# A change to a kernel

A Trainium2 kernel in raw Bass. Each change is traced through the code before it is run; then its result is given, and at the end why.

## The inputs

The reference program's inputs, by name, type and shape:

~~~text
x: float32 [128, 32, 512]
cond_128: float32 [128, 128]
fside_S_0: float32 [32]
L0_cond_W0: float32 [128, 128]
L0_cond_b0: float32 [128]
L0_cond_W1: float32 [128, 128]
L0_cond_b1: float32 [128]
L0_cond_W2: float32 [128, 8]
L0_cond_b2: float32 [8]
L0_cond_weight: float32 [8, 32, 32, 1]
L0_cond_bias_k: float32 [8, 32]
L0_ffn_A: float32 [4, 16, 512]
L0_ffn_B: float32 [4, 512, 16]
L0_ffn_Wr: float32 [4, 512]
L1_cond_weight: float32 [32, 8, 9]
L1_cond_c_weight: float32 [32, 128]
L1_ffn_w_gate: float32 [1376, 512]
L1_ffn_w_up: float32 [1376, 512]
L1_ffn_w_down: float32 [512, 1376]
~~~

## The kernel

This version passes the check below. Parts that the changes do not touch are left out, as marked.

~~~python
from contextlib import ExitStack
import numpy as np
import concourse.bass as bass
from concourse import mybir
ALU = mybir.AluOpType
ACT = mybir.ActivationFunctionType
AX = mybir.AxisListType
F32 = mybir.dt.float32
F16 = mybir.dt.float16
I32 = mybir.dt.int32
U16 = mybir.dt.uint16
RMAX = bass.bass_isa.ReduceOp.max
ds = bass.ds
P = 128
BATCH, CHAN, H = 128, 32, 512
TOK = BATCH * CHAN
TILES = TOK // P
# ... lines 18 to 20 left out
SUP = 4
KTAP, PAD = 9, 4
KUP = 64.0
KT = H // P
EXP_N, TOPK, RANK, MIX_K = 4, 2, 16, 8
ER = EXP_N * RANK
AWN = ER + EXP_N
SCALE = 16.0 / 4.0
INNER = 1376
MT = -(-INNER // P)
# ... lines 31 to 33 left out
CHUNKS = TOK // NC
HALF = TOK // 2
SPILLED = 5
DC, DT = 256, 2
DCHUNKS = TOK // DC
CH = MT * DC
BLK = 32
# ... lines 41 to 54 left out
    before = np.broadcast_to((j < e).astype(np.float32).reshape(1, -1), (P, EXP_N * EXP_N))
    after = np.broadcast_to((j > e).astype(np.float32).reshape(1, -1), (P, EXP_N * EXP_N))
# ... lines 57 to 61 left out
PE_AT = {n: i + 1 for i, n in enumerate(PE_SETUP)}
EV_AT = {n: i + 1 for i, n in enumerate(EV_SETUP)}
def pick1(ap, i):
    if isinstance(i, int):
        return ap[:, i]
    one = ap[:, ds(i, 1)]
    return one.rearrange("p a b -> p (a b)") if len(one.shape) == 3 else one.rearrange("p a b c -> p (a b) c")
class Chain:
    def __init__(self, eng, sem):
        self.eng, self.sem, self.base, self.n = eng, sem, 0, 0
# ... lines 72 to 85 left out
    def end(self, start, count, per):
        assert self.n == per, (self.n, per)
        self.base, self.n = start + count * per, 0
def build(nc, a, out):
    with ExitStack() as ctx:
        def sb(name, shape, dt):
            return ctx.enter_context(nc.sbuf_tensor("sb_" + name, shape, dt))
        def sem(name):
            return ctx.enter_context(nc.semaphore(name))
        def dram(name, shape):
            return nc.dram_tensor(name, shape, F32, kind="Internal").ap()
        KB = 1024
        WT = 8 * INNER_P * 2
        O_A, O_B, O_WG, O_WU = 0, 64 * KB, 128 * KB, 128 * KB + WT
# ... lines 100 to 117 left out
        xT = at(O_B, [8, TOK], F16)
# ... lines 119 to 123 left out
        OWN = [slice(0, P // 2), slice(P // 2, P)]
# ... lines 125 to 166 left out
        w2 = at(o + 3072, [1, MIX_K], F32)[:, 0]
        b2 = at(o + 3104, [1, MIX_K], F32)[:, 0]
        b01 = at(o + 3136, [1, 2], F32)[:, 0]
        side = at(o + 3144, [1, 1], F32)[:, 0]
        smx = at(o + 3148, [1, 4], F32)[:, 0]
        expv = at(o + 3164, [1, MIX_K], F32)[:, 0]
        att = at(o + 3196, [1, MIX_K], F32)[:, 0]
        biask = at(o + 3228, [1, CHAN], F32)[:, 0]
        attT = at(o + 3356, [1, P], F32)[:, 0]
        cw = at(o + 3868, [1, P], F32)[:, 0]
        cwT = at(o + 4380, [1, CHAN], F32)[:, 0]
        attexp = at(o + 4508, [TILES, MIX_K], F32)
        aw = at(o + 6144, [1, H], F32)[:, 0]
        bnat = at(o + 8192, [4, ER], F32)
        mixnat = at(o + 9216, [2, P], F32)
        def prep_buffers(region, o):
            return (view(region, o, [2, H], F32), view(region, o + 4 * KB, [2, H], F32),
                    view(region, o + 8 * KB, [2, 8 * P], F16), view(region, o + 12 * KB, [8, NB], F32))
        prep_a, prep_b = prep_buffers(wd_region, 0), prep_buffers(arena, O_A + 48 * KB)
        wbd = view(wd_region, 13 * KB, [2, KTAP, P // 2], F16)
        wdnat = at(O_A + 16 * KB, [KT, INNER], F32)
        xq = at(O_WU, [1, SUP * H], U16)[:, 0]
        xv = at(O_WU + 4 * KB, [2, SUP * H], F32)
        xhl = view(wd_region, 0, [2, 2, SUP * H], F16)
        gbuf = at(O_A, [2, TOK], F32)
        ubuf = at(O_A, [2, TOK], F32)
        graw = at(O_A + 32 * KB, [2, HALF], F32)
        gq = at(O_A + 48 * KB, [1, HALF], U16)[:, 0]
        sq = at(O_A + 52 * KB, [1, HALF], U16)[:, 0]
        sig = at(O_A + 56 * KB, [1, HALF], F32)[:, 0]
        nv = at(O_WG, [2, HALF], F32)
        R_OFF = O_B
        R_END = R_OFF + (MT - SPILLED) * TOK * 4
# ... lines 200 to 205 stand in the diff
        qu = at(O_A + 40 * KB, [2, HALF], U16)
        vg = at(O_A + 48 * KB, [1, HALF], F32)[:, 0]
        vu = (at(O_A + 56 * KB, [1, HALF], F32)[:, 0], at(R_END, [1, HALF], F32)[:, 0])
        assert R_END + HALF * 4 <= O_WU + WT
        o = O_A
        pd = at(o, [2, SPILLED * DC], F32)
        o += 2 * SPILLED * DC * 4
        qd = at(o, [1, CH], U16)[:, 0]
        o += CH * 2
        vd = at(o, [1, CH], F32)[:, 0]
        o += CH * 4
        hd = at(o, [2, 2 * CH], F16)
        o += 2 * CH * 4
        ob = at(o, [2, DT * H], F32)
        o += 2 * DT * H * 4
        otmp = at(o, [2, H], F32)
        o += 2 * H * 4
        assert o <= R_OFF
        x1b = at(R_END, [2, DT * H], F32)
        assert R_END + 2 * DT * H * 4 <= O_WU + WT
        cst = sb("cst", [P, C_END], F32)
        id16 = sb("id16", [P, P], F16)
        ones = sb("ones", [P, P], F32)
        ctxcol = sb("ctxcol", [P, TILES], F32)
        gS = sb("gS", [P, MT], F32)
        uS = sb("uS", [P, MT], F32)
        dS = sb("dS", [P, KT], F32)
        dR = sb("dR", [P, KT], F32)
        rS = sb("rS", [P, 2, 1], F32)
        rowv = sb("rowv", [P, H], F32)
        dgS = sb("dgS", [P, P], F32)
        st_hi = sb("st_hi", [P, 2 * MT], F32)
        st_lo = sb("st_lo", [P, 2 * MT], F32)
        st = sb("st", [P, 5, 2], F32)
        red = sb("red", [P, 5, 2], F32)
        rg = sb("rg", [P, 5, 16], F32)
        vm = sb("vm", [P, 4], F32)
        vmq = sb("vmq", [P, 2], U16)
        st2 = sb("st2", [P, 2], F32)
        ident = cst[:, C_ID:C_ID + P]
        bank = [ctx.enter_context(nc.psum_tensor(f"bank{i}", [P, 512], F32)) for i in range(8)]
        X, G, S, U, O = range(5)
        SC, INV, ZP, NSC, NINV, NZP = 0, 1, 2, 3, 4, 12
        def par(which, col):
# ... lines 250 to 257 stand in the diff
        s_wdn = sem("down_rows_loaded")
        s_pe = sem("setup_pe")
        s_ev = sem("setup_evacuated")
        s_act = sem("setup_act")
        s_wbd = sem("conv_weights_split")
        s_hi0 = sem("x1_high")
        s_lo0 = sem("x1_low")
        s_zero = sem("zeroed")
        s_none = sem("carries_waits")
        dch = sem("vector_steps")
        pch = sem("pool_steps")
        s_xin = sem("xin_loaded")
        s_xres = sem("xres_loaded")
        s_bd = sem("mix_ready")
        s_y0 = sem("y0_done")
        s_y0e = sem("y0_evacuated")
        s_ze = sem("z_evacuated")
        s_d4 = sem("logits_shifted")
        s_exp = sem("gates_exp")
        s_gm = sem("gated_mid")
        s_gt = sem("gated_mid_turned")
        s_gte = sem("gated_mid_copied")
        s_dl = sem("delta_done")
        s_x1 = sem("x1_ready")
        s_x1o = sem("x1_stored")
        s_cv = sem("conv_done")
        s_cve = sem("conv_evacuated")
        wn_in = [sem(f"wn_loaded{i}") for i in range(2)]
        wn_used = [sem(f"wn_used{i}") for i in range(2)]
        hl_ready = [sem(f"w_split{i}") for i in range(2)]
        hl_turned = [sem(f"w_turned{i}") for i in range(2)]
        wt_copied = [sem(f"w_copied{i}") for i in range(2)]
        s_mixn = sem("setup_loaded_pool")
        s_z1 = sem("z_tile_done")
        s_dg = sem("diagonal_ready")
        s_row = sem("row_scales_done")
        s_ob = sem("out_ready")
        s_st = sem("stats_ready")
        s_red = sem("range_reduced")
        s_par = sem("range_known")
        s_vm = sem("largest_gate")
        s_vma = sem("largest_gate_act")
        xq_q = sem("x_quantised")
        xq_v = sem("x_integer")
        xq_hi = sem("x_high")
        xq_lo = sem("x_low")
        xq_t = sem("x_turned")
        xq_ed = sem("x_turned_copied_dve")
        xq_ea = sem("x_turned_copied_act")
        g_mm = sem("gate_mm")
        g_ev = sem("gate_evacuated")
        g_st = [sem(f"gate_stored{i}") for i in range(2)]
        g_rd = sem("gate_reduced")
        u_mm = sem("up_mm")
        u_ev = sem("up_evacuated")
        u_st = [sem(f"up_stored{i}") for i in range(2)]
        u_rd = sem("up_reduced")
        s_gin = [sem(f"gate_loaded{i}") for i in range(2)]
        s_gq = sem("gate_quantised")
        s_nv = sem("gate_integer")
        s_sig = sem("sigmoid_done")
        s_sq = sem("sigmoid_quantised")
        s_pr = sem("gated_ready")
        s_pst = [sem(f"gated_stored{i}") for i in range(2)]
        s_p9 = sem("late_gate_product_loaded")
        s_pin = [sem(f"product_inputs_loaded{i}") for i in range(2)]
        s_q2g = sem("product_gate_quantised")
        s_q2u = sem("product_up_quantised")
        s_vg2 = sem("product_gate_integer")
        s_vu2 = sem("product_up_integer")
        s_po = sem("product_ready")
        s_pos = [sem(f"product_stored{i}") for i in range(2)]
        s_din = [sem(f"down_input_loaded{i}") for i in range(2)]
        s_dq = sem("down_quantised")
        s_dv = sem("down_integer")
        s_dhi = sem("down_high")
        s_dlo = sem("down_low")
        s_dmm = sem("down_mm")
        s_dev = sem("down_evacuated")
# ... lines 337 to 342 stand in the diff
        GATED_AFTER = 3
        TURN_AFTER = {t: 2 * (GROUPS - 1) + k for k, t in enumerate((0, 1, 2, 3, 5))}
        assert max(TURN_AFTER.values()) == MT - 1
        UNIT_AFTER = {5: 0, 7: 1}
        LAST_UNIT_AFTER = {2: 0, 4: 1}
        def settle_wait(eng, *waits):
            for s, v in waits:
                eng.wait_ge(s, v)
            eng.sem_inc(s_none, 1)
        MIX_STEPS = 14
        def mix(eng, E, pc, g):
            def part(k, dst, lo=0, n=P):
                rep = attrep[lo:lo + n, g * GT:(g + 1) * GT, k] if isinstance(g, int) else \
                    attrep[lo:lo + n, ds(g * GT, GT), k]
                s_ = [n, GT, CHAN]
                return E.tensor_tensor(dst, mixT[lo:lo + n, k].unsqueeze(1).broadcast_to(s_),
                                       rep.unsqueeze(2).broadcast_to(s_), ALU.mult)
            acc = mixacc[:, 0].rearrange("p (t o) -> p t o", t=GT)
            tmp = [mixtmp[:, j].rearrange("p (t o) -> p t o", t=GT) for j in range(2)]
            pc(part(0, acc))
            for k in range(1, MIX_K):
                pc.then(part(k, tmp[k % 2]))
                if k < MIX_K - 1:
                    pc(E.tensor_tensor(acc, acc, tmp[k % 2], ALU.add))
            pc.settle()
            if not isinstance(g, int):
                eng.wait_ge(s_y0, g * GT)
            for b in range(BPT):
                r = slice(CHAN * b, CHAN * (b + 1))
                E.tensor_tensor(mixbd[r, :, r], acc[r], tmp[(MIX_K - 1) % 2][r], ALU.add).then_inc(s_bd, 1)
            eng.wait_ge(s_bd, g * BPT + BPT)
        block = ctx.enter_context(nc.Block())
        @block.sync
        def _(sp):
# ... lines 377 to 401 left out
            with sp.Fori(0, GROUPS - 1) as g:
# ... lines 403 to 409 left out
                for s in range(2):
                    settle_wait(sp, (wn_used[s], g + 2))
# ... lines 412 to 422 left out
            for s in range(2):
                sp.sem_inc(g_st[s], 16)
            def load_units(m):
                settle_wait(sp, (wn_used[0], m + U0 + 1))
                sp.dma_start(wn[:, 0], wu_v[ds(m * P, P), :]).then_inc(wn_in[0], 16)
                settle_wait(sp, (wn_used[1], m + U1 + 1))
                sp.dma_start(wn3[:, 1], wd_v[:, :, ds(m * P, P)]).then_inc(wn_in[1], 16)
            def load_last_units():
                sp.wait_ge(wn_used[0], MT - 1 + U0 + 1)
                sp.dma_start(wn[0:LAST, 0], wu_v[(MT - 1) * P:INNER, :]).then_inc(wn_in[0], 16)
                sp.wait_ge(wn_used[1], MT - 1 + U1 + 1)
                sp.dma_start(wn3[:, 1, :, 0:LAST], wd_v[:, :, (MT - 1) * P:INNER]).then_inc(wn_in[1], 16)
            gd_v, ud_v, sd_v, od_v = (t.rearrange("m p t -> p m t") for t in (gd, ud, sd, od))
            def store_gate(m, slot):
                sp.wait_ge(g_ev, (m + 1) * CHUNKS + 4)
                sp.dma_start(pick1(gd_v, m), gbuf[:, slot]).then_inc(g_st[slot], 16)
            load_units(0)
            store_gate(0, 0)
            with sp.Fori(0, (MT - 3) // 2) as i:
                for s in range(2):
                    load_units(i * 2 + s + 1)
                    store_gate(i * 2 + s + 1, 1 - s)
            load_units(MT - 2)
            store_gate(MT - 2, 1)
            load_last_units()
            store_gate(MT - 1, 0)
            def load_gate(m, half):
                sp.wait_ge(s_gq, m * 2 + half - 1)
                sp.dma_start(graw[:, half], pick1(gd_v, m)[:, half * HALF:(half + 1) * HALF])\
                    .then_inc(s_gin[half], 16)
            def store_gated(m, half):
                settle_wait(sp, (s_pr, m * 2 + half + 1))
                sp.dma_start(pick1(sd_v, m)[:, half * HALF:(half + 1) * HALF], nv[:, half]).then_inc(s_pst[half], 16)
# ... lines 456 to 466 stand in the diff
                sp.wait_ge(g_st[s], 16 + 16 * N_SLOT[s])
                sp.sem_inc(u_st[1 - s], 16)
                sp.sem_inc(s_pst[s], 16)
            for half in range(2):
                sp.dma_start(graw[:, half], gd_v[:, 0, half * HALF:(half + 1) * HALF]).then_inc(s_gin[half], 16)
            load_gate(1, 0)
            store_gated(0, 0)
            store_up(0, 0)
# ... lines 475 to 511 stand in the diff
            def load_chunk(c, slot):
                src = od_v[:, :, c * DC:(c + 1) * DC] if isinstance(c, int) else od_v[:, :, ds(c * DC, DC)]
                sp.dma_start(pd[:, slot].rearrange("p (m t) -> p m t", m=SPILLED), src).then_inc(s_din[slot], 16)
            def load_x1(c, slot):
                sp.dma_start(x1b[:, slot].rearrange("p (i h) -> p i h", i=DT), rows_of(rows, c))\
                    .then_inc(s_x1i[slot], 16)
            def store_out(c, slot):
                settle_wait(sp, (s_ob, c * DT + DT))
                sp.dma_start(rows_of(out_v, c), ob[:, slot].rearrange("p (i h) -> p i h", i=DT))\
                    .then_inc(s_out[slot], 16)
            sp.wait_ge(s_pos[0], 16 + 16 * SPILLED)
            sp.wait_ge(s_pos[1], 16 + 16 * SPILLED)
            sp.wait_ge(s_q2u, 2 * MT)
            for c in range(2):
                load_chunk(c, c)
            sp.wait_ge(s_par, 5)
            for c in range(2):
                sp.sem_inc(s_out[c], 16)
                load_x1(c, c)
            with sp.Fori(0, (DCHUNKS - 2) // 2) as i:
                for s in range(2):
                    settle_wait(sp, (s_dq, i * 4 + s * 2 + 1))
                    load_chunk(i * 2 + s + 2, s)
                    store_out(i * 2 + s, s)
                    load_x1(i * 2 + s + 2, s)
            for c in (DCHUNKS - 2, DCHUNKS - 1):
                store_out(c, c % 2)
            for s in range(2):
                sp.wait_ge(s_out[s], 16 + 16 * (DCHUNKS // 2))
        @block.vector
        def _(dve):
            ch = Chain(dve, dch)
            V = nc.vector
# ... lines 545 to 560 left out
            dve.sem_inc(u_rd, 2)
# ... lines 562 to 609 left out
            def prep(buffers, u, slot, norm, clear=False, factor=None):
# ... lines 611 to 621 left out
                last = V.tensor_tensor(wi.rearrange("p (b k) -> p b k", k=BLK),
                                       w.rearrange("p (b k) -> p b k", k=BLK), b(wsc[:, 2]), ALU.mult)
                if clear:
                    ch.then(last)
                    pad = wn[LAST:P, 0] if slot == 0 else wn[:, 1].rearrange("p (t i) -> p t i", t=KT)[:, :, LAST:P]
                    last = V.memset(pad, 0.0)
                last.then_inc(wn_used[slot], 1)
                dve.wait_ge(wn_used[slot], u + 2)
                ch(V.tensor_scalar(wi, wi, MAGIC, MAGIC, ALU.add, ALU.subtract))
                if norm is not None:
                    ch.then(V.tensor_reduce(wsc[:, 4, 0:1], wsc[:, 1], AX.X, ALU.max))
                    power_of_two(wsc[:, 4, 1:2], wsc[:, 4, 0:1])
                    if factor is None:
# ... lines 635 to 661 left out
            def z_out(g):
                for h in range(2):
                    rows = aggb[:, 0, h * SUP + g * GT:h * SUP + g * GT + SUP] if isinstance(g, int) else \
# ... lines 665 to 703 left out
            def add_delta(g):
# ... lines 705 to 708 left out
                for s in range(2):
                    settle_wait(dve, (s_hi0, g * 4 + s * 2 + 2))
# ... lines 711 to 715 left out
            def y_range(g, part):
                lo, hi = PARTS[part]
                dve.wait_ge(s_cve, g * GT + hi + 2)
                v = y1[:, g * GT + lo:g * GT + hi] if isinstance(g, int) else y1[:, ds(g * GT + lo, hi - lo)]
                col = g * len(PARTS) + part
                col = slice(col, col + 1) if isinstance(g, int) else ds(col, 1)
# ... lines 722 to 729 left out
            with dve.Fori(0, GROUPS - 1) as g:
# ... lines 731 to 738 left out
            ch.end(start, GROUPS - 1, PER)
# ... lines 740 to 746 left out
            def known_range(which, n, k=None):
# ... lines 748 to 756 left out
                ch.then(V.tensor_scalar(r, red[:, which, :], 0.0, 1.0 if k is None else k, ALU.max, ALU.mult))
# ... lines 758 to 766 left out
                if k is not None:
# ... lines 768 to 774 left out
            def x_integer(c, s):
                dve.wait_ge(xq_q, c + 1)
                dve.wait_ge(xq_hi, c + 1)
                if not (isinstance(c, int) and c < 2):
# ... lines 779 to 784 left out
            def x_copy(c):
                for t in range(3):
                    dve.wait_ge(xq_t, c * SUP + t + 1 + 2 * SUP)
                    tile = c * SUP + t
                    dst = xT[:, :, tile * P:(tile + 1) * P] if isinstance(c, int) else xT[:, :, ds(tile * P, P)]
# ... lines 790 to 796 left out
            with dve.Fori(0, (CHUNKS - 2) // 2) as i:
# ... lines 798 to 805 left out
            def raw_range(m, half, buf, slot, ev, rd):
                dve.wait_ge(ev, m * CHUNKS + (half + 1) * CHUNKS // 2 + 4)
                col = m * 2 + half
                col = slice(col, col + 1) if isinstance(m, int) else ds(col, 1)
                v = buf[:, slot, half * HALF:(half + 1) * HALF]
                ch(V.tensor_reduce(st_hi[:, col], v, AX.X, ALU.max))
                last = V.tensor_reduce(st_lo[:, col], v, AX.X, ALU.min)
                if half == 0:
                    ch(last)
                else:
                    last.then_inc(rd, 1)
            def gate_range(m, slot):
                for half in range(2):
                    raw_range(m, half, gbuf, slot, g_ev, g_rd)
            def units(m, clear=False):
                prep(prep_b, m + U0, 0, uS[:, m:m + 1] if isinstance(m, int) else uS[:, ds(m, 1)], clear,
                     factor=par(X, SC))
                prep(prep_b, m + U1, 1, None, clear)
            gate_range(0, 0)
            start = ch.start()
            PER = 2 * (PREP_G + PREP_D + 3)
            with dve.Fori(0, (MT - 3) // 2) as i:
                ch.iteration(start, i, PER)
                for s in range(2):
                    units(i * 2 + s)
                    gate_range(i * 2 + s + 1, 1 - s)
            ch.end(start, (MT - 3) // 2, PER)
            units(MT - 3)
            gate_range(MT - 2, 1)
            units(MT - 2, clear=True)
            units(MT - 1)
            gate_range(MT - 1, 0)
            dve.wait_ge(g_rd, 2 + MT)
            known_range(G, 2 * MT)
            dve.sem_inc(s_par, 1)
            dve.wait_ge(s_vma, 1)
            V.tensor_scalar(vm[:, 0:1], vmq[:, 0:1], -1.0, par(G, ZP), ALU.mult, ALU.add).then_inc(s_vm, 1)
            dve.wait_ge(s_vma, 2)
# ... lines 844 to 874 stand in the diff
            def product(k, half, dst):
                n = k * 2 + half
                dve.wait_ge(s_q2g, n + 1)
                dve.wait_ge(s_po, n + 2)
                V.tensor_scalar(vg, qg[:, half], par(S, ZP), None, ALU.subtract).then_inc(s_vg2, 1)
                settle_wait(dve, (s_vg2, n + 1), (s_vu2, n + 1))
                V.tensor_tensor_reduce(dst, vg, vu[half], 1.0, st2[:, 1:2], ALU.mult, ALU.max,
                                       st2[:, 1:2]).then_inc(s_po, 1)
                dve.wait_ge(s_po, n + 3)
                col = slice(n, n + 1) if isinstance(n, int) else ds(n, 1)
                ch.then(V.tensor_reduce(st_lo[:, col], dst, AX.X, ALU.min))
            def keep(m, half):
                return pick1(kept, m - SPILLED)[:, half * HALF:(half + 1) * HALF]
            for k in range(2):
                for half in range(2):
                    product(k, half, keep(MT - 1 - k, half))
            start = ch.start()
            with dve.Fori(0, SPILLED) as m:
                ch.iteration(start, m, 2)
                for half in range(2):
                    settle_wait(dve, (s_pos[half], m * 16 + 16))
                    product(m + 2, half, prod[:, half])
            ch.end(start, SPILLED, 2)
            for half in range(2):
                dve.wait_ge(s_pos[half], 16 + 16 * SPILLED)
            for m in range(SPILLED, MT - 2):
                for half in range(2):
                    product(m + 2, half, keep(m, half))
            ch.then(V.tensor_tensor(vm[:, 3:4], par(S, SC), par(U, SC), ALU.mult))
            ch(V.tensor_reduce(st[:, O, 1:2], st_lo[:, 0:2 * MT], AX.X, ALU.min, negate=True))
            ch(V.tensor_scalar(st[:, O, 0:1], st2[:, 1:2], 1.0, None, ALU.mult))
            known_range(O, 0, k=vm[:, 3:4])
            dve.sem_inc(s_par, 1)
            def d_integer(c, s):
                settle_wait(dve, (s_dq, c * 2 + 2))
# ... lines 910 to 921 left out
            def d_room(pair, s):
                dve.wait_ge(s_x1i[s], pair * 16 + 16)
                dve.wait_ge(s_out[s], pair * 16 + 16)
# ... lines 925 to 931 left out
            with dve.Fori(0, (DCHUNKS - 2) // 2) as i:
# ... lines 933 to 942 left out
        def _(act):
# ... lines 944 to 955 left out
            act.sem_inc(u_ev, 4)
# ... lines 957 to 967 left out
            def copy_weights(u, slot, dst):
                settle_wait(act, (hl_turned[slot], u + 2))
                A.activation(dst, bank[4 + slot][:, :].bitcast(F16).rearrange("p (a b) -> p a b", a=8), ACT.Copy)\
                    .then_inc(wt_copied[slot], 1)
            def y0_out(g, between=None):
                for t in range(GT):
# ... lines 974 to 977 left out
                    if between is not None and t in (1, 3):
# ... lines 979 to 991 left out
            def conv_out(g, t):
                settle_wait(act, (s_cv, g * GT + t + 1))
                tile = g * GT + t
                bias = ctxcol[:, tile:tile + 1] if isinstance(g, int) else ctxcol[:, ds(tile, 1)]
                A.activation(pick1(y1, tile), bank[t % 2][:, :], ACT.Identity, bias=bias, scale=1.0 / KUP)\
# ... lines 997 to 1001 left out
            with act.Fori(0, GROUPS - 1) as g:
# ... lines 1003 to 1016 left out
            for t in range(GT):
                conv_out(GROUPS - 1, t)
                m = TURN_AFTER.get(t)
                if m is not None:
                    copy_weights(m // 2, m % 2, wgT[:, :, m * P:(m + 1) * P])
            def x_quant(c):
                settle_wait(act, (xq_v, c + 1))
                v = y1[:, c * SUP:(c + 1) * SUP] if isinstance(c, int) else y1[:, ds(c * SUP, SUP)]
# ... lines 1025 to 1030 left out
            def x_copy(c):
                settle_wait(act, (xq_t, c * SUP + SUP + 2 * SUP))
                tile = c * SUP + SUP - 1
                dst = xT[:, :, tile * P:(tile + 1) * P] if isinstance(c, int) else xT[:, :, ds(tile * P, P)]
                A.activation(dst, bank[7][:, :].bitcast(F16).rearrange("p (a b) -> p a b", a=8), ACT.Copy)\
                    .then_inc(xq_ea, 1)
            def first_gate_out(c, s):
                settle_wait(act, (g_mm, c + 1))
                dst = gbuf[:, 0, c * NC:(c + 1) * NC] if isinstance(c, int) else gbuf[:, 0, ds(c * NC, NC)]
# ... lines 1040 to 1050 left out
            with act.Fori(0, (CHUNKS - 4) // 2) as i:
# ... lines 1052 to 1060 left out
            x_copy(CHUNKS - 1)
            for c in range(CHUNKS - 3, CHUNKS):
                first_gate_out(c, c % 2)
            def raw_out(pair, m, slot, c, buf, place, mm, ev, rd, stored, scale):
                if c == 0:
                    act.wait_ge(stored[slot], pair * 16 + 16)
                    act.wait_ge(rd, m + 1)
                settle_wait(act, (mm, m * CHUNKS + c + 1))
                col = scale[:, m:m + 1] if isinstance(m, int) else scale[:, ds(m, 1)]
                A.activation(buf[:, place, c * NC:(c + 1) * NC], bank[c % 4][:, :], ACT.Copy, scale=col)\
                    .then_inc(ev, 1)
            def copy_unit(m, slot):
                if slot == 0:
                    copy_weights(m + U0, 0, wuT[:, :, m * P:(m + 1) * P] if isinstance(m, int) else
                                 wuT[:, :, ds(m * P, P)])
                else:
                    copy_weights(m + U1, 1, wdT8[:, m] if isinstance(m, int) else
                                 wdT8[:, ds(m, 1)].rearrange("p a b c -> p (a b) c"))
            def gate_step(pair, slot):
                m = pair * 2 + slot
                for c in range(CHUNKS):
                    raw_out(pair, m, slot, c, gbuf, slot, g_mm, g_ev, g_rd, g_st, gS)
                    if c in UNIT_AFTER:
                        copy_unit(m - 1, UNIT_AFTER[c])
            with act.Fori(0, (MT - 1) // 2) as i:
                gate_step(i, 1)
                gate_step(i + 1, 0)
            def gate_quant(m, half):
                n = m * 2 + half
                act.wait_ge(s_gin[half], m * 16 + 16)
                act.wait_ge(s_nv, n + 1)
                A.activation(gq, graw[:, half], ACT.Identity, bias=par(G, ZP), scale=par(G, INV)).then_inc(s_gq, 1)
            def gate_sigmoid(m, half):
                n = m * 2 + half
# ... lines 1095 to 1105 stand in the diff
                            act.wait_ge(s_par, 2)
                            A.activation(vmq[:, 0:1], par(G, 5), ACT.Identity, bias=par(G, ZP), scale=par(G, INV))\
                                .then_inc(s_vma, 1)
                            act.wait_ge(s_vm, 1)
                            A.activation(vm[:, 1:2], vm[:, 0:1], ACT.Sigmoid, scale=par(G, NSC)).then_inc(s_vma, 1)
                            for s in range(2):
                                act.wait_ge(g_st[s], 16 + 16 * N_SLOT[s])
                    elif c == 1:
                        gate_quant(m - 1, 1)
                    elif c == 3:
                        gate_sigmoid(m - 1, 1)
                    if c == 5:
                        gate_quant(m, 0)
                    if c == 7:
# ... lines 1120 to 1130 stand in the diff
                A.activation(qg[:, half], gate, ACT.Identity, bias=par(S, ZP), scale=par(S, NINV)).then_inc(s_q2g, 1)
                A.activation(qu[:, half], up, ACT.Identity, bias=par(U, ZP), scale=par(U, INV)).then_inc(s_q2u, 1)
                settle_wait(act, (s_q2u, n + 1))
                A.activation(vu[half], qu[:, half], ACT.Identity, bias=par(U, NZP)).then_inc(s_vu2, 1)
            act.wait_ge(s_par, 4)
            for half in range(2):
                factors(0, half, nv[:, half], ubuf[:, 1, half * HALF:(half + 1) * HALF])
# ... lines 1138 to 1147 stand in the diff
                    c = i * 2 + s
                    act.wait_ge(s_din[s], i * 16 + 16)
                    act.wait_ge(s_dv, c + 1)
                    A.activation(qd[:, 0:SPILLED * DC], pd[:, s], ACT.Identity, bias=par(O, ZP), scale=par(O, INV))\
                        .then_inc(s_dq, 1)
                    A.activation(qd[:, SPILLED * DC:].rearrange("p (m t) -> p m t", t=DC), kept[:, :, ds(c * DC, DC)],
                                 ACT.Identity, bias=par(O, ZP), scale=par(O, INV)).then_inc(s_dq, 1)
                    act.wait_ge(s_dv, c + 2)
                    act.wait_ge(s_dmm, c * DT + DT)
                    A.activation(hd[:, s, 0:CH], vd, ACT.Copy).then_inc(s_dhi, 1)
        @block.gpsimd
        def _(pool):
            G_ = nc.gpsimd
            pc = Chain(pool, pch)
            def load(dst, src, signal):
                pool.dma_start(dst, src).then_inc(signal, 16)
            load(cw[0:CHAN, :], a["L1_cond_c_weight"], s_mixn)
            mix_v = a["L0_cond_weight"].rearrange("k o i a -> (k o) (i a)").rearrange("(t p) i -> p t i", p=P)
            for j in range(BPT):
                load(mixnat[:, :, CHAN * j:CHAN * (j + 1)], mix_v, s_mixn)
                load(side[CHAN * j:CHAN * (j + 1), :], a["fside_S_0"].rearrange("(p a) -> p a", a=1), s_mixn)
            pool.wait_ge(s_bd, BPT)
            start = pc.start()
            with pool.Fori(0, GROUPS - 1) as i:
                pc.iteration(start, i, MIX_STEPS)
                mix(pool, G_, pc, i + 1)
            pc.end(start, GROUPS - 1, MIX_STEPS)
            for which in (X, G, S, U, O):
                pool.wait_ge(s_st, which + 1)
                G_.partition_all_reduce(red[:, which, :], st[:, which, :], P, RMAX).then_inc(s_red, 1)
        @block.tensor
        def _(pe):
            T = nc.tensor
            for s in range(2):
# ... lines 1182 to 1190 left out
            for t in range(KT):
                last = T.transpose(bank[1][:, t * AWN:(t + 1) * AWN], aw[0:AWN, t * P:(t + 1) * P],
                                   cst[0:AWN, C_ID:C_ID + AWN])
            last.then_inc(s_pe, 1)
            for t in range(4):
                last = T.transpose(bank[2][0:ER, t * P:(t + 1) * P], bnat[:, t], ident)
            last.then_inc(s_pe, 1)
            for t in range(2):
                last = T.transpose(bank[3][:, t * P:(t + 1) * P], mixnat[:, t], ident)
            last.then_inc(s_pe, 1)
# ... lines 1201 to 1212 left out
            for b in range(BPT):
                last = T.matmul(bank[1][CHAN * b:CHAN * (b + 1), 0:TILES], biask[0:MIX_K, :], attT_v[:, b],
                                start=True, stop=True)
            last.then_inc(s_pe, 1)
            condT_v = condT.rearrange("d (t b) -> d b t", b=BPT)
            for b in range(BPT):
                last = T.matmul(bank[2][CHAN * b:CHAN * (b + 1), 0:TILES], cwT, condT_v[:, b], start=True, stop=True)
            last.then_inc(s_pe, 1)
# ... lines 1221 to 1223 left out
            for t in range(KT):
                last = T.matmul(bank[4][:, 0:AWN], ones[:, :], awT[:, t], start=(t == 0), stop=(t == KT - 1))
            last.then_inc(s_pe, 1)
            def turn(wsp, u, slot):
                pe.wait_ge(hl_ready[slot], u + 1)
                pe.wait_ge(wt_copied[slot], u + 1)
                for b in range(8):
                    last = T.transpose(b16(4 + slot)[:, b * P:(b + 1) * P], wsp[:, slot, b * P:(b + 1) * P], id16[:, :])
                last.then_inc(hl_turned[slot], 1)
            pe.wait_ge(s_ev, EV_AT["sumaw"])
            def y0(g, t):
                pe.wait_ge(s_y0e, g * GT + t + 1)
                for k in range(KT):
                    last = T.matmul(bank[t % 2][:, k * P:(k + 1) * P], xin[:, t, k * P:(k + 1) * P], mixbd[:, t],
                                    start=True, stop=True)
                last.then_inc(s_y0, 1)
            def z(g, t):
                pe.wait_ge(s_y0e, g * GT + t + 3)
                for k in range(KT):
                    last = T.matmul(bank[2 + t // SUP][:, (t % SUP) * AWN:(t % SUP + 1) * AWN],
                                    y0T[:, t % 2, k * P:(k + 1) * P], awT[:, k], start=(k == 0), stop=(k == KT - 1))
                last.then_inc(s_z1, 1)
            def mixed(g):
                pe.wait_ge(s_bd, g * BPT + BPT)
                pe.wait_ge(s_xin, g * 16 + 16)
                if not isinstance(g, int):
# ... lines 1250 to 1256 left out
            def turn_gated(g):
                if isinstance(g, int):
                    pe.wait_ge(s_gm, g + 1)
                else:
                    settle_wait(pe, (s_gm, g + 1), (wt_copied[0], g), (wt_copied[1], g))
                for h in range(2):
                    for t in range(SUP):
                        last = T.transpose(bank[4 + h][0:ER, t * P:(t + 1) * P], gmid[:, h * SUP + t], ident)
                    last.then_inc(s_gt, 1)
# ... lines 1266 to 1272 left out
            def convolve(g, t):
# ... lines 1274 to 1276 left out
                for k in range(KTAP):
# ... lines 1278 to 1280 left out
                    for i in range(2):
                        last = T.matmul(bank[t % 2][OWN[i], :], wbd[OWN[i], 1, k], xpair[i][OWN[i], t, k:k + H],
                                        start=False, stop=(k == KTAP - 1))
                last.then_inc(s_cv, 1)
# ... lines 1285 to 1287 left out
            with pe.Fori(0, GROUPS - 1) as g:
# ... lines 1289 to 1299 left out
            for t in range(GT):
                convolve(GROUPS - 1, t)
                m = TURN_AFTER.get(t)
                if m is not None:
                    turn(prep_a[2], m // 2, m % 2)
            def x_turn(c, s):
                pe.wait_ge(xq_lo, c + 1)
                for t in range(SUP):
# ... lines 1308 to 1311 left out
                    for b in range(8):
                        src = xhl[:, s, b // KT, t * H + (b % KT) * P:t * H + (b % KT + 1) * P]
                        last = T.transpose(b16(4 + t)[:, b * P:(b + 1) * P], src, id16[:, :])
                    last.then_inc(xq_t, 1)
            pe.wait_ge(wt_copied[0], U0 + 1)
            pe.wait_ge(wt_copied[1], U1 + 1)
            def product(w, m, rhs_of, dst):
                n = 0
                for k in range(KT):
                    for wh, xh in ((0, 0), (0, 1), (1, 0)):
                        blk = wh * KT + k
                        lhs = w[:, blk, m * P:(m + 1) * P] if isinstance(m, int) else w[:, blk, ds(m * P, P)]
                        last = T.matmul(dst, lhs, rhs_of(xh * KT + k), start=(n == 0), stop=(n == 3 * KT - 1))
                        n += 1
                return last
            def first_gate(c, s):
                settle_wait(pe, (xq_ed, c * 3 + 6), (xq_ea, c + 2), (g_ev, c + 3))
                product(wgT, 0, lambda b: xT[:, b, c * NC:(c + 1) * NC] if isinstance(c, int) else
# ... lines 1330 to 1332 left out
            with pe.Fori(0, (CHUNKS - 2) // 2) as i:
# ... lines 1334 to 1339 left out
            def project(m, w, mm, ev, unit=None, after=UNIT_AFTER):
                for c in range(CHUNKS):
                    pe.wait_ge(ev, m * CHUNKS + c + 1)
                    product(w, m, lambda b: xT[:, b, c * NC:(c + 1) * NC], bank[c % 4][:, :]).then_inc(mm, 1)
                    if unit is not None and c in after:
# ... lines 1345 to 1347 left out
            with pe.Fori(0, MT - 1) as i:
                project(i + 1, wgT, g_mm, g_ev, i)
            pe.wait_ge(g_ev, MT * CHUNKS + 4)
            project(0, wuT, u_mm, u_ev, MT - 1, LAST_UNIT_AFTER)
            pe.wait_ge(wt_copied[0], U0 + MT + 1)
            with pe.Fori(0, MT - 1) as i:
                project(i + 1, wuT, u_mm, u_ev)
# ... lines 1355 to 1359 left out
            def down(c, s):
                pe.wait_ge(s_dlo, c + 1)
                for t in range(DT):
                    pe.wait_ge(s_dev, c * DT + t + 1)
                    n = 0
                    for m in range(MT):
                        for vh, wh in ((0, 0), (0, 1), (1, 0)):
                            o_ = vh * CH + m * DC + t * P
                            last = T.matmul(bank[s * DT + t][:, :], hd[:, s, o_:o_ + P], wdT[:, m, wh],
                                            start=(n == 0), stop=(n == 3 * MT - 1))
                            n += 1
                    last.then_inc(s_dmm, 1)
            pe.wait_ge(u_ev, MT * CHUNKS + 4)
            with pe.Fori(0, DCHUNKS // 2) as i:
# ... lines 1374 to 1391 left out
~~~

## The check

Each version is built for the chip and then run in the instruction-level simulator with its race detector on. The run must end, and the outputs must be finite and agree with the reference within bounds. A version can fail by a data race, a semaphore race, a deadlock, NaN or inf, wrong values, a read of memory that it has not written, or a refusal by the build. The simulator fills memory that was never written with NaN and refuses most reads of bytes that still belong to an earlier tile.

## Change 1, to the kernel above

~~~diff
--- before.py
+++ after.py
@@ -200,6 +200,7 @@
         kept = at(R_OFF, [MT - SPILLED, TOK], F32)
         pin = at(O_A, [2, HALF], F32)
         uin = at(O_A + 16 * KB, [2, HALF], F32)
+        pin0, uin0 = (kept[:, i].rearrange("p (a b) -> p a b", a=2) for i in (1, 2))
         pin9 = kept[:, 3].rearrange("p (a b) -> p a b", a=2)
         prod = kept[:, 0].rearrange("p (a b) -> p a b", a=2)
         qg = at(O_A + 32 * KB, [2, HALF], U16)
@@ -250,8 +251,8 @@
             return rg[:, which, col:col + 1]
         x1d = dram("x1_rows", (TOK, H))
         gd = dram("gate_raw", (MT, P, TOK))
-        ud = dram("up_raw", (MT, P, TOK))
-        sd = dram("gated_raw", (MT, P, TOK))
+        ud = dram("up_raw", (MT - 2, P, TOK))
+        sd = dram("gated_raw", (MT - 1, P, TOK))
         od = dram("product_raw", (SPILLED, P, TOK))
         s_load = sem("setup_loaded")
         s_wk = sem("conv_weights_loaded")
@@ -337,6 +338,7 @@
         s_x1i = [sem(f"x1_loaded{i}") for i in range(2)]
         s_out = [sem(f"out_stored{i}") for i in range(2)]
         N_SMALL = 15
+        N_UP = (MT // 2, (MT - 2) // 2)
         N_SLOT = ((MT + 1) // 2, MT // 2)
         U0, U1 = N_SLOT
         PAIR_AFTER = {5: 0, 6: 1}
@@ -456,11 +458,10 @@
             def store_up(m, slot):
                 sp.wait_ge(u_ev, (m + 1) * CHUNKS + 4)
                 sp.dma_start(pick1(ud_v, m), ubuf[:, 1 - slot]).then_inc(u_st[slot], 16)
-            def up_step(m, slot, last=False):
+            def up_step(m, slot):
                 load_gate(m, 1)
                 store_gated(m - 1, 1)
-                if not last:
-                    load_gate(m + 1, 0)
+                load_gate(m + 1, 0)
                 store_gated(m, 0)
                 store_up(m, slot)
             for s in (1, 0):
@@ -475,37 +476,41 @@
             with sp.Fori(0, (MT - 3) // 2) as i:
                 for s in range(2):
                     up_step(i * 2 + s + 1, 1 - s)
-            up_step(MT - 2, 1)
-            up_step(MT - 1, 0, last=True)
-            store_gated(MT - 1, 1)
+            load_gate(MT - 2, 1)
+            store_gated(MT - 3, 1)
+            load_gate(MT - 1, 0)
+            store_gated(MT - 2, 0)
+            load_gate(MT - 1, 1)
+            store_gated(MT - 2, 1)
             for s in range(2):
-                sp.wait_ge(u_st[s], 16 + 16 * N_SLOT[s])
-                sp.wait_ge(s_pst[s], 16 + 16 * MT)
+                sp.wait_ge(u_st[s], 16 + 16 * N_UP[s])
+                sp.wait_ge(s_pst[s], 16 + 16 * (MT - 1))
                 sp.sem_inc(s_pos[s], 16)
             sp.wait_ge(u_ev, MT * CHUNKS + 4)
             for half in range(2):
                 sp.dma_start(pin9[:, half], sd_v[:, MT - 2, half * HALF:(half + 1) * HALF]).then_inc(s_p9, 16)
-            def load_factors(k, half):
-                m = k - 2
-                sp.wait_ge(s_q2u, k * 2 + half - 1)
-                sp.dma_start(pin[:, half], pick1(sd_v, m)[:, half * HALF:(half + 1) * HALF])\
-                    .then_inc(s_pin[half], 16)
-                sp.dma_start(uin[:, half], pick1(ud_v, m)[:, half * HALF:(half + 1) * HALF])\
-                    .then_inc(s_pin[half], 16)
+            def load_factors(m, half, gate, up):
+                sp.dma_start(gate[:, half], pick1(sd_v, m)[:, half * HALF:(half + 1) * HALF]).then_inc(s_pin[half], 16)
+                sp.dma_start(up[:, half], pick1(ud_v, m)[:, half * HALF:(half + 1) * HALF]).then_inc(s_pin[half], 16)
             def store_product(m, half):
                 settle_wait(sp, (s_po, (m + 2) * 2 + half + 3))
                 sp.dma_start(pick1(od_v, m)[:, half * HALF:(half + 1) * HALF], prod[:, half])\
                     .then_inc(s_pos[half], 16)
             for half in range(2):
-                load_factors(2, half)
+                load_factors(0, half, pin0, uin0)
+            for half in range(2):
+                sp.wait_ge(s_q2u, 3 + half)
+                load_factors(1, half, pin, uin)
             with sp.Fori(0, SPILLED) as m:
                 for half in range(2):
-                    load_factors(m + 3, half)
+                    store_product(m, half)
                 for half in range(2):
-                    store_product(m, half)
-            with sp.Fori(0, MT - 3 - SPILLED) as i:
+                    settle_wait(sp, (s_q2u, m * 2 + half + 7))
+                    load_factors(m + 2, half, pin, uin)
+            with sp.Fori(SPILLED, MT - 4) as m:
                 for half in range(2):
-                    load_factors(i + SPILLED + 3, half)
+                    settle_wait(sp, (s_q2u, m * 2 + half + 7))
+                    load_factors(m + 2, half, pin, uin)
             out_v = out.rearrange("(t b) o h -> (b o) t h", b=BPT)
             def rows_of(v, c):
                 return v[:, c * DT:(c + 1) * DT] if isinstance(c, int) else v[:, ds(c * DT, DT)]
@@ -844,31 +849,38 @@
             ch.then(V.tensor_scalar(vmq[:, 1:2], vm[:, 1:2], SIG_ONE, None, ALU.mult))
             ch.then(V.tensor_tensor(vm[:, 2:3], vm[:, 0:1], vmq[:, 1:2], ALU.mult))
             ch.then(V.tensor_scalar(st[:, S, 0:1], vm[:, 2:3], -1.0, None, ALU.mult))
-            def gated(m, half, m_up, half_up, place):
+            def gated(m, half, beside=None):
                 n = m * 2 + half
                 dve.wait_ge(s_gq, n + 1)
                 dve.wait_ge(s_pst[half], m * 16 + 16)
                 V.tensor_scalar(nv[:, half], gq, -1.0, par(G, ZP), ALU.mult, ALU.add).then_inc(s_nv, 1)
-                raw_range(m_up, half_up, ubuf, place, u_ev, u_rd)
+                if beside is not None:
+                    m_up, half_up, place = beside
+                    raw_range(m_up, half_up, ubuf, place, u_ev, u_rd)
                 dve.wait_ge(s_sig, n + 1)
                 V.tensor_scalar(sq, sig, SIG_ONE, None, ALU.mult).then_inc(s_sq, 1)
                 settle_wait(dve, (s_sq, n + 2))
                 V.tensor_tensor_reduce(nv[:, half], nv[:, half], sq, 1.0, st2[:, 0:1], ALU.mult, ALU.max,
                                        st2[:, 0:1]).then_inc(s_pr, 1)
-            gated(0, 0, 0, 0, 1)
+            gated(0, 0, (0, 0, 1))
             start = ch.start()
-            with dve.Fori(0, (MT - 1) // 2) as i:
+            with dve.Fori(0, (MT - 3) // 2) as i:
                 ch.iteration(start, i, 6)
                 for s in range(2):
                     m = i * 2 + s + 1
-                    gated(m - 1, 1, m - 1, 1, 1 - s)
-                    gated(m, 0, m, 0, s)
-            ch.end(start, (MT - 1) // 2, 6)
-            gated(MT - 1, 1, MT - 1, 1, 1)
+                    gated(m - 1, 1, (m - 1, 1, 1 - s))
+                    gated(m, 0, (m, 0, s))
+            ch.end(start, (MT - 3) // 2, 6)
+            gated(MT - 3, 1, (MT - 3, 1, 1))
+            gated(MT - 2, 0, (MT - 2, 0, 0))
+            gated(MT - 2, 1, (MT - 2, 1, 0))
+            gated(MT - 1, 0, (MT - 1, 0, 1))
+            gated(MT - 1, 1)
             dve.wait_ge(s_pr, 2 * MT)
             ch(V.tensor_scalar(st[:, S, 1:2], st2[:, 0:1], 1.0, None, ALU.mult))
             ch.then(V.tensor_scalar(vm[:, 3:4], par(G, SC), 1.0 / SIG_ONE, None, ALU.mult))
             known_range(S, 0, k=vm[:, 3:4])
+            raw_range(MT - 1, 1, ubuf, 1, u_ev, u_rd)
             dve.wait_ge(u_rd, 2 + MT)
             known_range(U, 2 * MT)
             dve.sem_inc(s_par, 2)
@@ -1095,11 +1107,19 @@
                 act.wait_ge(s_nv, n + 2)
                 act.wait_ge(s_sq, n + 1)
                 A.activation(sig, nv[:, half], ACT.Sigmoid, scale=par(G, NSC)).then_inc(s_sig, 1)
-            def up_step(pair, slot):
+            def up_step(pair, slot, last=False):
                 m = pair * 2 + slot
                 for c in range(CHUNKS):
                     raw_out(pair, m, slot, c, ubuf, 1 - slot, u_mm, u_ev, u_rd, u_st, uS)
-                    if isinstance(m, int):
+                    if last:
+                        for h, (quantise, sigmoid) in enumerate(((0, 1), (2, 4), (5, 6))):
+                            at_ = (m - 1, 1) if h == 0 else (m, h - 1)
+                            if c == quantise:
+                                gate_quant(*at_)
+                            if c == sigmoid:
+                                gate_sigmoid(*at_)
+                        continue
+                    if isinstance(m, int) and m == 0:
                         if c in LAST_UNIT_AFTER:
                             copy_unit(MT - 1, LAST_UNIT_AFTER[c])
                         if c == 5:
@@ -1120,11 +1140,11 @@
                         gate_sigmoid(m, 0)
             act.wait_ge(g_rd, 2 + MT - 1)
             up_step(0, 0)
-            with act.Fori(0, (MT - 1) // 2) as i:
+            with act.Fori(0, (MT - 3) // 2) as i:
                 up_step(i, 1)
                 up_step(i + 1, 0)
-            gate_quant(MT - 1, 1)
-            gate_sigmoid(MT - 1, 1)
+            up_step((MT - 2) // 2, 1)
+            up_step((MT - 1) // 2, 0, last=True)
             def factors(k, half, gate, up):
                 n = k * 2 + half
                 settle_wait(act, (s_po, n + 1))
@@ -1138,10 +1158,13 @@
             act.wait_ge(s_p9, 32)
             for half in range(2):
                 factors(1, half, pin9[:, half], ubuf[:, 0, half * HALF:(half + 1) * HALF])
-            with act.Fori(0, MT - 2) as i:
+            for half in range(2):
+                act.wait_ge(s_pin[half], 32)
+                factors(2, half, pin0[:, half], uin0[:, half])
+            with act.Fori(0, MT - 3) as i:
                 for half in range(2):
-                    act.wait_ge(s_pin[half], i * 32 + 32)
-                    factors(i + 2, half, pin[:, half], uin[:, half])
+                    act.wait_ge(s_pin[half], i * 32 + 64)
+                    factors(i + 3, half, pin[:, half], uin[:, half])
             act.wait_ge(s_par, 5)
             with act.Fori(0, DCHUNKS // 2) as i:
                 for s in range(2):
~~~

### Trace

1. The diff, hunk by hunk.
   - `pin0`, `uin0`: views of `kept[:, 1]` and `kept[:, 2]`, two halves each.
   - `ud` shrinks to MT - 2 rows, `sd` to MT - 1.
   - `N_UP` is new.
   - SP `up_step` loses `last`.
   - The SP tail is unrolled. Final waits use `N_UP` and MT - 1. `load_factors` takes its buffers and loses its inner wait; row 0 goes to pin0/uin0 and row 1 to pin/uin. The spilled loop stores first and then loads, and a second loop covers rows 7 and 8.
   - DVE `gated` takes an optional `beside`. The loop is one pair shorter, four calls are unrolled, and `raw_range(MT - 1, 1)` moves behind `known_range(S)`.
   - ACT `up_step` gains `last`, with quantise/sigmoid packed into the last projection's chunks.
   - ACT factors: k=2 from pin0/uin0 at `s_pin >= 32`, and k=3..10 at `i * 32 + 64`.

2. Numbers. INNER 1376 gives MT = 11. TOK = 4096 and HALF = 2048. An eight-chunk CHUNKS (NC = 512) fits the bank width and the c values used. `kept` is 6 rows of 16 KiB from 64 KiB: row 0 (prod) 64-80, row 1 80-96, row 2 96-112, row 3 (pin9) 112-128, row 4 128-144 (nv), row 5 144-160. xT covers 64-128. `ubuf` is 0-32, and pin and uin lie over its two places.

3. Do the smaller DRAM tensors still hold every row? `store_up` runs for m=0 and then 1..8 (four trips of two), so `ud` rows 0..8 fit nine. `store_gated` reaches (9,1), so `sd` rows 0..9 fit ten. Row 10 is not stored; factors(0) reads it from nv and ubuf place 1. Row 9's up is read from ubuf place 0 and its gate from `sd_v[:, MT - 2]`. All indices are inside.

4. Are the final store counts right? Slot 0 stores m=0,2,4,6,8, so 5; slot 1 stores 1,3,5,7, so 4. `N_UP` = (5, 4), giving 96 and 80. `s_pst` ends at 16 + 160 = 176 = 16 + 16·10. ACT at m=9 (pair 4, slot 1) needs `u_st[1] >= 80`, which store 7 gives. At m=10 (pair 5, slot 0) it needs 96, which store 8 gives. The counts match.

5. Can the packed last projection deadlock? ACT m=10: c=0 quantises (9,1), c=1 sigmoid (9,1), c=2 quantises (10,0), c=4 its sigmoid, c=5 quantises (10,1), c=6 its sigmoid.
   - SP `load_gate(10, 0)` waits `s_gq >= 19`, met by (9,0) at m=9 c=5. `load_gate(10, 1)` waits 20, met at m=10 c=0.
   - DVE gated(10,0) wants `s_pst[0] >= 176`, from store (9,0). Its `raw_range(10, 0)` wants `u_ev >= 88`, met after c=3, before the sigmoid at c=4.
   - DVE gated(9,1) wants `u_ev >= 84`, met before m=10 starts. gated(10,1) has no range, so it does not wait on c=7.
   - `u_rd >= 11` at m=10 c=0 needs ranges 0..8; range (8,1) runs during m=9.

   No cycle appears.

6. Places and chain steps. Even m lies in place 1 and odd m in place 0; the loop and the tail (8→1, 9→0, 10→1) agree. Chain steps per DVE trip are 2·(1+2) = 6, equal to the declared 6. `raw_range(MT - 1, 1)` brings `u_rd` to 13 before `known_range(U)`. It reads only ubuf and writes column 21; the same reduce-then-wait shape precedes `known_range(G)`. `m == 0` keeps `copy_unit(MT - 1)` in the first step only.

7. May pin0/uin0 be overwritten or written early? SP waits `u_ev >= 92` before loading them. ACT's last evacuation follows the last `u_mm`, so PE has finished with xT. The `u_st` and `s_pst` waits cover the DRAM sources. Later writers of kept rows 1 and 2 are `keep(6)` and `keep(7)`, whose products need factors long after k=2. Bytes are free in both directions.

8. May pin/uin be loaded over ubuf? `sp.wait_ge(s_q2u, 3 + half)`: 3 means n=0..2 were read, which covers ubuf place 1 half 0 and place 0 half 0; 4 adds half 1. In the loop, m=0 loads row 2 at `s_q2u >= 7 + half`, after n=6+half (k=3, row 1). m=4 waits 15 + half and m=6 waits 19 + half, again after the previous occupant. Clear.

9. Does each `s_pin` wait name exactly one set of increments? Each `load_factors` adds 32 to `s_pin[half]` by two DMAs. In the old code the next load on a half waited for `s_q2u` 5 + half, meaning factors(2, half) had read its data and so had passed its `s_pin >= 32`. One load per half was in flight.
   - Now `load_factors(0, half, pin0, uin0)` is issued, then `load_factors(1, half, pin, uin)` after only `s_q2u >= 3 + half`.
   - Value 3 comes from factors(1, 0), which depends on `s_par` and `s_p9 >= 32`. Neither waits for `s_pin`.
   - So four DMAs may be in flight on `s_pin[0]`: gate row 0, up row 0, gate row 1, up row 1, worth 64.
   - ACT's `act.wait_ge(s_pin[half], 32)` stands in front of `factors(2, half, pin0...)`.

10. Does something else order row 0's completion before row 1's increments? SP has only the `s_q2u` wait between them. The pin9 DMAs precede them on the queue, but completion of pin9 says nothing about later ones. The Trainium skill's DMA page says that completion is not FIFO per issuing engine, and that two DMAs in flight sharing one semaphore let a wait pass on the later one's early increments while the earlier data is stale. So 32 can be made of row 0's partial counts plus row 1's. Nothing closes this.

11. Other `s_pin` waits. For i=0, 64 needs all of rows 0 and 1, and row 2's load waits for `s_q2u >= 7 + half`, behind that wait. These are exact. `store_product(0)` needs `s_po >= 7`, reached by product(2, 0), whose inputs are already loaded, so moving stores ahead of loads is no cycle.

12. Forecast. Counts, buffers and the last projection hold. The one open place is `s_pin[half] >= 32`, which increments of two unordered loads can meet. The consequence would be a read of pin0/uin0 before it lands, but the ambiguity of the wait itself is met first, as a semaphore race. That race is present in the ordering graph whatever the timing.

Verdict before the run: it fails with a semaphore race (chance of passing: 10 in 100).

### Result

The version failed with a semaphore race.

~~~text
SemaphoreRace: Activation (I-3370) waits for semaphore $176 product_inputs_loaded0 >= 32, which can be met by SP (I-368) (incremented it to 16), SP (I-369) (incremented it to 32) and also by SP (I-373) (incremented it to 48), SP (I-374) (incremented it to 64): on hardware the wait may pass after either.
~~~

## Trying a fix

Steps 9 and 10 found this fault. Activation I-3370 is the half-0 wait `s_pin[half] >= 32` before `factors(2, ...)`; SP I-368 and I-369 load row 0, I-373 and I-374 row 1. A repair must count row 0 apart; delaying row 1 would undo the overlap. Half 1 shares the slip.

~~~diff
--- before.py
+++ after.py
@@ -323,4 +323,5 @@
         s_p9 = sem("late_gate_product_loaded")
         s_pin = [sem(f"product_inputs_loaded{i}") for i in range(2)]
+        s_pin0 = [sem(f"first_product_inputs_loaded{i}") for i in range(2)]
         s_q2g = sem("product_gate_quantised")
         s_q2u = sem("product_up_quantised")
@@ -490,7 +491,7 @@
             for half in range(2):
                 sp.dma_start(pin9[:, half], sd_v[:, MT - 2, half * HALF:(half + 1) * HALF]).then_inc(s_p9, 16)
-            def load_factors(m, half, gate, up):
-                sp.dma_start(gate[:, half], pick1(sd_v, m)[:, half * HALF:(half + 1) * HALF]).then_inc(s_pin[half], 16)
-                sp.dma_start(up[:, half], pick1(ud_v, m)[:, half * HALF:(half + 1) * HALF]).then_inc(s_pin[half], 16)
+            def load_factors(m, half, gate, up, signal=s_pin):
+                sp.dma_start(gate[:, half], pick1(sd_v, m)[:, half * HALF:(half + 1) * HALF]).then_inc(signal[half], 16)
+                sp.dma_start(up[:, half], pick1(ud_v, m)[:, half * HALF:(half + 1) * HALF]).then_inc(signal[half], 16)
             def store_product(m, half):
                 settle_wait(sp, (s_po, (m + 2) * 2 + half + 3))
@@ -498,5 +499,5 @@
                     .then_inc(s_pos[half], 16)
             for half in range(2):
-                load_factors(0, half, pin0, uin0)
+                load_factors(0, half, pin0, uin0, s_pin0)
             for half in range(2):
                 sp.wait_ge(s_q2u, 3 + half)
@@ -1160,9 +1161,9 @@
                 factors(1, half, pin9[:, half], ubuf[:, 0, half * HALF:(half + 1) * HALF])
             for half in range(2):
-                act.wait_ge(s_pin[half], 32)
+                act.wait_ge(s_pin0[half], 32)
                 factors(2, half, pin0[:, half], uin0[:, half])
             with act.Fori(0, MT - 3) as i:
                 for half in range(2):
-                    act.wait_ge(s_pin[half], i * 32 + 64)
+                    act.wait_ge(s_pin[half], i * 32 + 32)
                     factors(i + 3, half, pin[:, half], uin[:, half])
             act.wait_ge(s_par, 5)
~~~

Row 0 alone brings `s_pin0[half]` to 32. Row 1 brings `s_pin[half]` to 32, and row 2 loads only after `s_q2u >= 7 + half`, behind that wait; later rows repeat this. Eight loop trips match rows 1 to 8. Two semaphores are added, which the 256 on the core, of which some are reserved, should hold. Buffers and issue order stay. The main risk is a fault elsewhere in the change that this message hid. Chance of passing: 86 in 100.

The patched version passed the check.

The pass confirms that separate counts for row 0 remove the race and that the lowered count of the wait in the loop fits; no further fault came up, and the patched version was not run on a chip. The patch cures the fault for both halves. It keeps row 1's early load and every other part of the change, adds no order between the loads, and costs two semaphores. The text before the run says that a repair must count row 0 apart, which is too strong. By the printed lines a wait for `s_pin[half] >= 64` in front of `factors(2, ...)` would be exact too, since row 2's load waits behind it, but it would hold that read until row 1 had landed as well; that was not run.

## Why change 1 failed

The deciding rule is that a wait for a count of DMA increments is exact only if every increment it does not count is ordered after the wait or after the increments that it counts. The Trainium skill's DMA page gives the hardware reason: partial counts of two DMAs in flight add up. The old bound of `s_q2u` 5 + half put the next load behind the consumer's wait. On a chip ACT could read stale bytes in `pin0` or `uin0`; that was not run.

The trace in hindsight. The forecast before the first run was right. Steps 9 and 10 decided it, and they hold. The message names half 0 alone; half 1 runs through the same lines. The patched version's pass agrees with steps 3 to 8 on row counts, the packed last projection and the reuse of `kept` and `ubuf`, in the simulator only. Step 2 inferred NC, whose line is left out, and from it the value of CHUNKS (`CHUNKS = TOK // NC` is printed).

To carry over. When a load is given its own buffer so that the next load on the same semaphore can start sooner, check that the next load's increments are still ordered after the consumer's wait on the earlier count, or after the increments which that wait counts. Otherwise give one of the loads its own semaphore, or let the wait count both; a separate buffer does not separate the counts.
